# A change to a kernel

A Trainium2 kernel in raw Bass. Each change is traced through the code before it is run; then its result is given, and at the end why.

## The inputs

From the reference program:

~~~python
kernel_name = 'mk_metaformer_d2_conv_nchw256_r2_059149'
~~~

The reference program's inputs, by name, type and shape:

~~~text
x: float32 [16, 128, 32, 32]
L0_conv_router_w1: float32 [8, 128]
L0_conv_router_b1: float32 [8]
L0_conv_router_w2: float32 [4, 8]
L0_conv_router_b2: float32 [4]
L0_conv_expert_w: float32 [4, 128, 128, 3, 3]
L0_conv_expert_gn_gamma: float32 [4, 128]
L0_conv_expert_gn_beta: float32 [4, 128]
L0_conv_shared_w: float32 [128, 128]
L0_conv_shared_gn_gamma: float32 [128]
L0_conv_shared_gn_beta: float32 [128]
L0_ffn_router_w: float32 [8, 128]
L0_ffn_w1: float32 [8, 341, 128]
L0_ffn_w2: float32 [8, 128, 341]
L0_ffn_w3: float32 [8, 341, 128]
L1_conv_w1: float32 [128, 128]
L1_conv_b1: float32 [128]
L1_conv_w2: float32 [1152, 128]
L1_conv_b2: float32 [1152]
L1_ffn_gate_w: float32 [128, 8]
L1_ffn_gate_b: float32 [8]
L1_ffn_w1: float32 [8, 128, 512]
L1_ffn_b1: float32 [8, 512]
L1_ffn_w2: float32 [8, 512, 128]
L1_ffn_b2: float32 [8, 128]
~~~

## The kernel

This version passes the check below. Parts that the changes do not touch are left out, as marked.

~~~python
from contextlib import ExitStack
import numpy as np
import concourse.bass as bass
from concourse import mybir
F32 = mybir.dt.float32
F16 = mybir.dt.float16
BF16 = mybir.dt.bfloat16
I32 = mybir.dt.int32
ALU = mybir.AluOpType
ACT = mybir.ActivationFunctionType
AX_X = mybir.AxisListType.X
P = 128
IMAGES, C, H, W = 16, 128, 32, 32
PIX = H * W
TPI = PIX // P
TOKENS = IMAGES * PIX
NT = TOKENS // P
HP, WP = H + 2, W + 2
TAPS = 9
EC = 4
E = 8
HID0, HID0P = 341, 384
NJ0 = HID0P // P
HID1 = 512
NJ1 = HID1 // P
CAP = -(-5 * TOKENS // (4 * E))
TILE = 512
QT = TILE // P
ROW = 132
REG = TOKENS + TILE
SLOTS = E * REG + TILE
TILES0 = 2 * TOKENS // TILE + E
TILES1 = TOKENS // TILE + E
FILL_ID = 65536.0
FLT_MAX = 3.4028234663852886e38
PER_A = 288
PER_C = 98
GN_GROUP = 16
MAGIC = float(0x5F3759DF)
SA, SS, S1, S3, S2, D1, D2 = range(7)
NS = 7
class Img:
    def __init__(self, q, k):
        self.b = q * 2 + k
        self.h = q + k // 2
        self.u = k % 2
        self.q, self.k = q, k
    def __add__(self, d):
        return Img(self.q, self.k + d)
def some(value):
    return not isinstance(value, int) or value > 0
def upto(value, last):
    return min(value, last) if isinstance(value, int) else value
def sweep(eng, n, step, line=None, per=0, first=1):
    for t in range(-1, 2 * first):
        step(Img(t // 2, t % 2))
    if line:
        line.enter(per)
    with eng.Fori(first, n // 2 - 1) as q:
        if line:
            line.next_pass(q - first)
        step(Img(q, 0))
        step(Img(q, 1))
        if line:
            line.end_pass()
    if line:
        line.leave(n // 2 - 1 - first)
    for t in range(n - 2, n + 2):
        step(Img(t // 2, t % 2))
def live(i, n):
    return not isinstance(i.b, int) or 0 <= i.b < n
class Line:
    def __init__(self):
        self.base, self.n = 0, 0
    def step(self):
        self.n += 1
        return self.base + self.n
    def enter(self, per):
        self.start, self.per = self.base + self.n, per
    def next_pass(self, done):
        self.base, self.n = done * self.per + self.start, 0
    def end_pass(self):
        assert self.n == self.per, f"a pass has {self.n} steps"
    def leave(self, passes):
        self.base, self.n = self.start + passes * self.per, 0
def bcast(ap, n):
    return ap.unsqueeze(2).to_broadcast([ap.shape[0], ap.shape[1], n])
def build(nc, a, out):
    slots = nc.dram_tensor("slot_rows", (SLOTS, ROW), F32, kind="Internal").ap()
    back0 = nc.dram_tensor("ffn0_rows", (2 * TOKENS, C), F32, kind="Internal").ap()
    parked = nc.dram_tensor("conv1_weights", (P, (1 + TAPS) * P), F32, kind="Internal").ap()
    back1 = nc.dram_tensor("ffn1_rows", (TOKENS, C), F32, kind="Internal").ap()
    ctx = ExitStack()
    with ctx:
        def sb(name, shape, dt=F32):
            return ctx.enter_context(nc.sbuf_tensor(name, shape, dt))
        sems = {}
        def apart(eng):
            eng.sem_inc(sem("passed_waits"), 1)
        def sem(name):
            if name not in sems:
                sems[name] = ctx.enter_context(nc.semaphore(name))
            return sems[name]
# ... lines 104 to 120 left out
        def carve(tensor):
            used = [0]
            def take(shape, dt=F32):
                n = -(-int(np.prod(shape)) * (2 if dt in (F16, BF16) else 4) // 4)
                ap = tensor[:, used[0]:used[0] + n]
                used[0] += n
                assert used[0] <= tensor.shape[1], (used[0], tensor.shape)
                if dt != F32:
                    ap = ap.bitcast(dt)
                if len(shape) == 2:
                    ap = ap.rearrange("p (a b) -> p a b", a=shape[0])
                elif len(shape) == 3:
                    ap = ap.rearrange("p (a b c) -> p a b c", a=shape[0], b=shape[1])
                return ap
            return take
# ... lines 136 to 208 left out
        diag = tC([TAPS, P])
        cacc = tC([PIX])
        tB = carve(work)
        xt = [tB([QT, ROW]) for _ in range(2)]
        xh = [tB([TILE], F16) for _ in range(2)]
        xl = [tB([TILE], F16) for _ in range(2)]
        sg = [tB([TILE]) for _ in range(2)]
        g32 = [tB([TILE]) for _ in range(4)]
        gh = [tB([NJ1, TILE], F16) for _ in range(2)]
        gl = [tB([NJ1, TILE], F16) for _ in range(2)]
        ysb = tB([TILE])
        yt = [tB([QT, C]) for _ in range(2)]
        idg = [tB([QT, 2]) for _ in range(2)]
        tT = carve(gl[0].rearrange("p j c -> p (j c)").bitcast(F32))
        b_big = tT([TILES0, E])
        b_thr = tT([E, 33])
        tT = carve(gl[1].rearrange("p j c -> p (j c)").bitcast(F32))
        b_one = [tT([TILES0]) for _ in range(4)]
        b_e = [tT([E]) for _ in range(4)]
        tF = carve(work)
        zf = [tF([PIX]) for _ in range(2)]
        rep = tF([PIX])
        nn = tF([PIX])
        finite = tF([PIX], I32)
        ocm = [tF([PIX]) for _ in range(2)]
# ... lines 234 to 249 left out
        VEC = dict(eg=0, eb=4, sg=8, sb=9, cb1=10, fb2=11, rw0=19, rw1=27, fb1=35, end=67)
        def vec(name, i=0, n=1):
            return vecs[:, VEC[name] + i:VEC[name] + i + n]
        psum = ctx.enter_context(nc.psum_tensor("banks", [P, 8, 512], F32))
# ... lines 254 to 275 left out
        NG = len(groups)
        NPL = len(plain)
        LOADS = 35
        @block.sync
        def _(sp):
            sp.wait_ge(sem("stage_zeroed"), 4)
            n = 0
            def load(dst, src, slow=False):
                nonlocal n
                n += 1
                sp.dma_start(dst, src, allow_slow_non_contiguous=slow).then_inc(sem("setup_loaded"), 16)
            load(nat_a, a["L0_conv_expert_w"].rearrange("e o c y x -> o e (c y x)"))
            load(nat_s, a["L0_conv_shared_w"])
# ... lines 289 to 326 left out
            with sp.Fori(1, IMAGES // 2) as q:
                for u in range(2):
                    if some(q * 2 + u - 1):
                        sp.wait_ge(sem("A_residual_read"), q * 2 + u - 1)
                    sp.dma_start(xcm[u], x_img[bass.ds(q * 2 + u, 1)].rearrange("b c n -> (b c) n")).then_inc(sem(f"x_loaded{u}"), 16)
            def tile_loads(p, n, before, choices):
                sp.wait_ge(sem(p + "table_ready"), 1)
                for e in range(E):
                    at_slot = sp.value_load(tail_i[0:1, e:e + 1], min_val=0, max_val=SLOTS - TILE)
                    sp.dma_start(slots[bass.ds(at_slot, TILE), :].rearrange("(q p) c -> p q c", p=P),
                                 fill).then_inc(sem(p + "tails"), 16)
                sp.wait_ge(sem(p + "tails"), 16 * E)
                sp.wait_ge(sem("zeroed"), 16 * (TOKENS // TILE + 1))
                if some(16 * choices * NT):
                    sp.wait_ge(sem(before + "scattered_rows"), 16 * choices * NT)
                def load_tile(i):
                    if some(i.b * 2 - 2):
                        sp.wait_ge(sem(p + "ids_copied"), i.b * 2 - 2)
                    apart(sp)
                    if some(i.b - 1):
                        sp.wait_ge(sem(p + "xt_done"), i.b - 1)
                    apart(sp)
                    row = sp.value_load(tab_i[0:1, 0, bass.ds(i.b, 1)], min_val=0, max_val=SLOTS - TILE)
                    sp.dma_start(xt[i.u], slots[bass.ds(row, TILE), :].rearrange("(q p) c -> p q c", p=P)).then_inc(sem(f"{p}xt_loaded{i.u}"), 16)
                for k in range(2):
                    load_tile(Img(0, k))
                with sp.Fori(1, n // 2) as q:
                    for k in range(2):
                        load_tile(Img(q, k))
            sp.wait_ge(sem("A_conv_done"), 3 * IMAGES)
            sp.dma_start(cw, parked).then_inc(sem("cw_loaded"), 16)
            tile_loads("B_", TILES0, "A_", 2)
            sp.wait_ge(sem("B_scattered"), 16 * QT * TILES0)
            def load_rows(i):
                if some(i.b - 1):
                    sp.wait_ge(sem("C_added"), i.b - 1)
                for k, dst in ((0, ya), (1, yb)):
                    src = back0[bass.ds(i.b * PIX + k * TOKENS, PIX), :]
                    sp.dma_start(dst[i.u], src.rearrange("(t p) c -> p t c", p=P)).then_inc(sem(f"C_rows_loaded{i.u}"), 16)
            for k in range(2):
                load_rows(Img(0, k))
            with sp.Fori(1, IMAGES // 2) as q:
                for k in range(2):
                    load_rows(Img(q, k))
            tile_loads("D_", TILES1, "C_", 1)
            sp.wait_ge(sem("D_scattered"), 16 * QT * TILES1)
            out_img = out.rearrange("b c h w -> b c (h w)")
            def final(i):
                nxt = i
                if live(nxt, IMAGES):
                    if some(nxt.b - 1):
                        sp.wait_ge(sem("F_added"), nxt.b - 1)
                    src = back1[bass.ds(nxt.b * PIX, PIX), :]
                    sp.dma_start(zf[nxt.u].rearrange("p (t c) -> p t c", t=TPI),
                                 src.rearrange("(t p) c -> p t c", p=P)).then_inc(sem(f"F_loaded{nxt.u}"), 16)
                old = i + (-2)
                if live(old, IMAGES):
                    sp.wait_ge(sem("F_out_ready"), old.b + 1)
                    dst = out_img[bass.ds(old.b, 1)].rearrange("b c n -> (b c) n")
                    sp.dma_start(dst, ocm[old.u]).then_inc(sem(f"F_stored{old.u}"), 16)
            sweep(sp, IMAGES, final)
            for u in range(2):
                sp.wait_ge(sem(f"F_stored{u}"), 16 * IMAGES // 2)
        @block.gpsimd
        def _(pool_e):
# ... lines 392 to 396 left out
            pool_e.memset(fill, 0.0).then_inc(sem("pool_steps"), 1)
            pool_e.wait_ge(sem("pool_steps"), line.step())
            pool_e.memset(fill[:, :, C:C + 1], FILL_ID).then_inc(sem("fill_ready"), 1)
            pool_e.memset(ident, 0.0).then_inc(sem("pool_steps"), 1)
            pool_e.wait_ge(sem("pool_steps"), line.step())
            pool_e.affine_select(out=ident, in_=ident, compare_op=ALU.not_equal, fill=1.0, base=0,
                                 pattern=[[-1, P]], channel_multiplier=1).then_inc(sem("pool_steps"), 1)
            pool_e.wait_ge(sem("pool_steps"), line.step())
            pool_e.memset(ones, 1.0).then_inc(sem("const_ready"), 1)
            pool_e.memset(ones_f, 1.0).then_inc(sem("pool_steps"), 1)
            pool_e.wait_ge(sem("pool_steps"), line.step())
            pool_e.affine_select(out=upper, in_=ones_f, compare_op=ALU.is_gt, fill=0.0, base=0,
                                 pattern=[[1, P]], channel_multiplier=-1).then_inc(sem("const_ready"), 1)
            pool_e.memset(group, 1.0 / GN_GROUP).then_inc(sem("pool_steps"), 1)
            pool_e.wait_ge(sem("pool_steps"), line.step())
            pattern = [[-GN_GROUP, P // GN_GROUP], [0, GN_GROUP]]
            pool_e.affine_select(out=group, in_=group, compare_op=ALU.is_ge, fill=0.0, base=0,
                                 pattern=pattern, channel_multiplier=1).then_inc(sem("pool_steps"), 1)
            pool_e.wait_ge(sem("pool_steps"), line.step())
            pattern = [[GN_GROUP, P // GN_GROUP], [0, GN_GROUP]]
            pool_e.affine_select(out=group, in_=group, compare_op=ALU.is_ge, fill=0.0, base=GN_GROUP - 1,
# ... lines 418 to 427 left out
            def scatters(p, i, choices):
                if not live(i, IMAGES):
                    return
                pool_e.wait_ge(sem(p + "slots_known"), i.b + 1)
                if choices == 2:
                    pool_e.wait_ge(sem(p + "rows2_ready"), i.b + 1)
                apart(pool_e)
                for k in range(choices):
                    for tt in range(TPI):
                        pool_e.indirect_dma_start(
                            slots, bass.IndirectOffsetOnAxis(ap=slot_i[:, k, tt:tt + 1], axis=0),
                            rows[k][:, tt, :], None, bounds_check=SLOTS - 1, oob_is_err=False
                        ).then_inc(sem(p + "scattered_rows"), 16)
            def tile_step(p, i, n, dst, limit):
                old = i + (-2)
                if live(old, n):
                    pool_e.wait_ge(sem(p + "yt_ready"), old.b + 1)
                    pool_e.wait_ge(sem(p + "ids_copied"), old.b * 2 + 2)
                    apart(pool_e)
                    for qq in range(QT):
                        pool_e.indirect_dma_start(
                            dst, bass.IndirectOffsetOnAxis(ap=idg[old.u][:, qq, 0:1].bitcast(I32), axis=0),
                            yt[old.u][:, qq, :], None, bounds_check=limit - 1, oob_is_err=False
                        ).then_inc(sem(p + "scattered"), 16)
                if live(i, n):
                    pool_e.wait_ge(sem(f"{p}xt_loaded{i.u}"), i.h * 16 + 16)
                    if some((i.b - 1) * (16 * QT)):
                        pool_e.wait_ge(sem(p + "scattered"), (i.b - 1) * (16 * QT))
                    apart(pool_e)
                    pool_e.tensor_copy(idg[i.u][:, :, 0:1].bitcast(I32), xt[i.u][:, :, C:C + 1]).then_inc(sem(p + "ids_copied"), 1)
                    pool_e.tensor_copy(idg[i.u][:, :, 1:2], xt[i.u][:, :, C + 1:C + 2]).then_inc(sem(p + "ids_copied"), 1)
            sweep(pool_e, IMAGES, lambda i: scatters("A_", i + (-1), 2))
            sweep(pool_e, TILES0, lambda i: tile_step("B_", i, TILES0, back0, 2 * TOKENS), first=2)
            def c_step(i):
                nxt = i + 1
                if live(nxt, IMAGES):
                    pool_e.wait_ge(sem(f"C_rows_loaded{nxt.u}"), nxt.h * 32 + 32)
                    pool_e.tensor_tensor(ya[nxt.u], ya[nxt.u], yb[nxt.u], ALU.add).then_inc(sem("C_y_summed"), 1)
                    pool_e.wait_ge(sem("C_inside"), nxt.b + 1)
                    apart(pool_e)
                    v = vpad[nxt.u]
                    pool_e.tensor_copy(v[:, 0:1, 1:W + 1], v[:, 2:3, 1:W + 1]).then_inc(sem("C_border_rows"), 1)
                    pool_e.tensor_copy(v[:, H + 1:H + 2, 1:W + 1], v[:, H - 1:H, 1:W + 1]).then_inc(sem("C_border_rows"), 1)
                    pool_e.wait_ge(sem("C_border_rows"), nxt.b * 2 + 2)
                    apart(pool_e)
                    pool_e.tensor_copy(v[:, :, 0:1], v[:, :, 2:3]).then_inc(sem("C_border_done"), 1)
                    pool_e.tensor_copy(v[:, :, W + 1:W + 2], v[:, :, W - 1:W]).then_inc(sem("C_border_done"), 1)
                scatters("C_", i + (-1), 1)
            sweep(pool_e, IMAGES, c_step)
            sweep(pool_e, TILES1, lambda i: tile_step("D_", i, TILES1, back1, TOKENS), first=2)
        @block.tensor
        def _(pe):
            pe.wait_ge(sem("pool_steps"), 6)
            pe.wait_ge(sem("const_ready"), 3)
            pe.wait_ge(sem("setup_loaded"), 16 * LOADS)
            pe.transpose(sm_a[:, 0:VEC["end"]], nat_v[0:VEC["end"], :], ident[0:VEC["end"], 0:VEC["end"]])
            pe.transpose(sm_a[0:8, 128:128 + EC], nat_r2[0:EC, :], ident[0:EC, 0:EC]).then_inc(sem("vecs_done"), 1)
            for g, (ins, _) in enumerate(plain):
                for j, x in enumerate(ins):
                    ins_ = pe.transpose(psum[:, g, j * P:(j + 1) * P], x, ident)
                ins_.then_inc(sem("plain_done"), 1)
            pe.wait_ge(sem("max_found"), 1)
# ... lines 490 to 501 left out
            pe.wait_ge(sem("setup_done"), 1)
            def turn(dst, blocks):
                for tt, x in enumerate(blocks):
                    last = pe.transpose(dst[:, tt * P:(tt + 1) * P], x, ident)
                return last
            def three(dst, wh, wl, nh, nl, start, stop):
                pe.matmul(dst, wh, nh, start=start, stop=False)
                pe.matmul(dst, wh, nl, start=False, stop=False)
                return pe.matmul(dst, wl, nh, start=False, stop=stop)
            def route_turn(p, i):
                pe.wait_ge(sem(p + "rows_ready"), i.b + 1)
                turn(tp, [rows[0][:, tt, 0:C] for tt in range(TPI)]).then_inc(sem(p + "nT_done"), 1)
            def logits(p, i, w):
                pe.wait_ge(sem(p + "nT_copied"), i.b + 1)
                if some(i.b):
                    pe.wait_ge(sem(p + "slots_known"), i.b)
                for tt in range(TPI):
                    last = pe.matmul(sm_b[:, tt * E:(tt + 1) * E], nT[:, tt * P:(tt + 1) * P], w, start=True, stop=True)
                last.then_inc(sem(p + "logits_done"), 1)
            def positions(p, i):
                pe.wait_ge(sem(p + "mask_ready"), i.b + 1)
                pos = sm_b[:, 64:64 + TPI * E]
                m = mask.rearrange("p t e -> p (t e)")
                pe.matmul(pos, upper, m, start=True, stop=False)
                for tt in range(TPI - 1):
                    later = mask[:, tt:tt + 1, :].to_broadcast([P, TPI - 1 - tt, E])
                    pe.matmul(pos[:, (tt + 1) * E:].rearrange("p (t e) -> p t e", e=E), ones, later, start=False, stop=False)
                before = msum16.unsqueeze(1).to_broadcast([P, TPI, E])
                pe.matmul(pos.rearrange("p (t e) -> p t e", e=E), ones, before, start=False, stop=True).then_inc(sem(p + "pos_done"), 1)
            def group_mean(i, j):
                n = i.b * 3 + j
                pe.wait_ge(sem("A_gstat"), n + 1)
                if some(n):
                    pe.wait_ge(sem("A_gsb"), n)
                pe.matmul(sm_a[:, 0:2], group, me2[:, (i.u + j) % 2, :], start=True, stop=True).then_inc(sem("A_gn_done"), 1)
# ... lines 537 to 608 left out
            def counts(p):
                pe.wait_ge(sem(p + "msum"), IMAGES)
                pe.matmul(sm_a[:, 32:32 + E], ones, msum16, start=True, stop=True).then_inc(sem(p + "counts_done"), 1)
            def ffn(p, n, nj, gated, w1, w3, w2):
                tbank = [psum[:, 0, :], psum[:, 1, :]]
                ybank, ytbank = psum[:, 6, :], psum[:, 7, :]
                nb = 2 if gated else 4
                def up(i, j, e):
                    c = i.b * nj + j
                    m = (i.u * nj + j) % nb
                    if some(c + 1 - nb):
                        pe.wait_ge(sem(p + ("g_done" if gated else "up_read")), c + 1 - nb)
                    dst = psum[:, 2 + 2 * m, :] if gated else psum[:, 2 + m, :]
                    ws = [x[:, bass.ds(e * (nj * P) + j * P, P)] for x in w1]
                    last = three(dst, *ws, xh[i.u], xl[i.u], True, True)
                    if gated:
                        ws = [x[:, bass.ds(e * (nj * P) + j * P, P)] for x in w3]
                        last = three(psum[:, 3 + 2 * m, :], *ws, xh[i.u], xl[i.u], True, True)
                    last.then_inc(sem(p + "up_done"), 1)
                def step(i):
                    nxt, old, older = i + 1, i + (-1), i + (-2)
                    if live(nxt, n):
                        pe.wait_ge(sem(f"{p}xt_loaded{nxt.u}"), nxt.h * 16 + 16)
                        if some(nxt.b - 1):
                            pe.wait_ge(sem(p + "xl_done"), nxt.b - 1)
                        turn(tbank[nxt.u], [xt[nxt.u][:, qq, 0:C] for qq in range(QT)]).then_inc(sem(p + "xt_done"), 1)
                    if live(i, n):
                        e = pe.value_load(tab_i[0:1, 1, bass.ds(i.b, 1)], min_val=0, max_val=E - 1)
                        pe.wait_ge(sem(p + "xl_done"), i.b + 1)
                        up(i, 0, e)
                    if live(older, n):
                        pe.wait_ge(sem(p + "y_copied"), older.b + 1)
                        if some(older.b):
                            pe.wait_ge(sem(p + "yt_ready"), older.b)
                        turn(ytbank, [ysb[:, qq * P:(qq + 1) * P] for qq in range(QT)]).then_inc(sem(p + "yt_done"), 1)
                    if live(i, n):
                        for j in range(1, nj):
                            up(i, j, e)
                    if live(old, n):
                        f = pe.value_load(tab_i[0:1, 1, bass.ds(old.b, 1)], min_val=0, max_val=E - 1)
                        pe.wait_ge(sem(p + "gl_done"), (old.b + 1) * nj)
                        if some(old.b):
                            pe.wait_ge(sem(p + "y_copied"), old.b)
                        for j in range(nj):
                            ws = [x[:, bass.ds(f * (nj * C) + j * C, C)] for x in w2]
                            last = three(ybank, *ws, gh[old.u][:, j, :], gl[old.u][:, j, :], j == 0, j == nj - 1)
                        last.then_inc(sem(p + "y_done"), 1)
                pe.wait_ge(sem(p + "table_ready"), 1)
                sweep(pe, n, step, first=2)
            counts("A_")
            ffn("B_", TILES0, NJ0, True, (wb1_h, wb1_l), (wb3_h, wb3_l), (wb2_h, wb2_l))
            def tap_half(i, half):
                h0 = half * (H // 2)
                for k in range(TAPS):
                    dy, dx = k // 3, k % 3
                    last = pe.matmul(pair[i.u][:, half * 512:(half + 1) * 512], diag[:, k, :],
                                     vpad[i.u][:, h0 + dy:h0 + dy + H // 2, dx:dx + W],
                                     start=(k == 0), stop=(k == TAPS - 1))
                return last
            def c_step(i):
                old, nxt = i + (-1), i + 1
                if live(old, IMAGES):
                    pe.wait_ge(sem("C_conv_copied"), old.b + 1)
                    if some(old.b):
                        pe.wait_ge(sem("C_nT_copied"), old.b)
                    turn(tp, [cacc[:, tt * P:(tt + 1) * P] for tt in range(TPI)]).then_inc(sem("C_tok_done"), 1)
                if live(nxt, IMAGES):
                    pe.wait_ge(sem("C_ntm"), nxt.b + 1)
                    if some(nxt.b - 1):
                        pe.wait_ge(sem("C_tok_added"), nxt.b - 1)
                    turn(tp, [ntm[:, tt, :] for tt in range(TPI)]).then_inc(sem("C_cm_done"), 1)
                if live(i, IMAGES):
                    pe.wait_ge(sem("C_diag"), i.b + 1)
                    pe.wait_ge(sem("C_border_done"), i.b * 2 + 2)
                    if some(i.b - 1):
                        pe.wait_ge(sem("C_conv_copied"), i.b - 1)
                    tap_half(i, 0)
                if live(old, IMAGES):
                    pe.wait_ge(sem("C_inside"), upto(old.b + 3, IMAGES))
                    route_turn("C_", old)
                if live(nxt, IMAGES):
                    pe.wait_ge(sem("C_inside"), nxt.b + 1)
                    if some(nxt.b):
                        pe.wait_ge(sem("C_wd_read"), nxt.b)
                    pe.matmul(sm_a[:, 0:1], cw[:, 0:P], pool[:, nxt.u, :], start=True, stop=True).then_inc(sem("C_h_done"), 1)
                if live(i, IMAGES):
                    tap_half(i, 1).then_inc(sem("C_conv_done"), 1)
                if live(old, IMAGES):
                    logits("C_", old, gate1_w)
                if live(nxt, IMAGES):
                    pe.wait_ge(sem("C_gelu"), nxt.b + 1)
                    for k in range(TAPS):
                        last = pe.matmul(sm_a[:, 8 + k:9 + k], cw[:, (1 + k) * P:(2 + k) * P], hg, start=True, stop=True)
                    last.then_inc(sem("C_wd_done"), 1)
                if live(old, IMAGES):
                    positions("C_", old)
# ... lines 705 to 708 left out
            def f_step(i):
                if live(i, IMAGES):
                    pe.wait_ge(sem("F_added"), i.b + 1)
                    if some(i.b - 1):
                        pe.wait_ge(sem("F_out_ready"), i.b - 1)
                    turn(pair[i.u], [osum[i.u][:, tt * P:(tt + 1) * P] for tt in range(TPI)]).then_inc(sem("F_turned"), 1)
            sweep(pe, IMAGES, f_step)
        @block.scalar
        def _(act):
# ... lines 718 to 720 left out
            for g, (ins, dst) in enumerate(plain):
                act.wait_ge(sem("plain_done"), g + 1)
                act.activation(dst, psum[:, g, 0:len(ins) * P], ACT.Copy).then_inc(sem("plain_copied"), 1)
            act.wait_ge(sem("scale_ready"), 1)
            for nat, s, hi in ((nat_d1.rearrange("p e f -> p (e f)"), D1, wd1_h), (nat_d2.rearrange("p e j c -> p (e j c)"), D2, wd2_h)):
# ... lines 726 to 729 left out
            def route_copy(p, i, choices):
                if choices == 2:
                    act.wait_ge(sem(p + "rows_ready"), i.b + 1)
                    act.activation(rows[1][:, :, 0:C], rows[0][:, :, 0:C], ACT.Copy).then_inc(sem(p + "rows2_ready"), 1)
                act.wait_ge(sem(p + "nT_done"), i.b + 1)
                act.activation(nT, tp, ACT.Copy).then_inc(sem(p + "nT_copied"), 1)
            def route_exp(p, i):
                act.wait_ge(sem(p + "shifted"), i.b + 1)
                act.activation(r8[1], r8[0], ACT.Exp).then_inc(sem(p + "exped"), 1)
            def a_silu(i, j):
                n = i.b * 3 + j
                act.wait_ge(sem("A_gsb"), n + 1)
                if some(n - 1):
                    act.wait_ge(sem("A_acc"), n - 1)
                par = (i.u + j) % 2
                act.activation(act_o[par], pair[par], ACT.Silu, scale=gsb[:, par, 0:1], bias=gsb[:, par, 1:2]).then_inc(sem("A_silu"), 1)
            def a_step(i):
# ... lines 747 to 751 left out
                if live(old, IMAGES):
                    act.wait_ge(sem("A_tok_done"), old.b + 1)
                    dst = tokens[:, bass.ds(old.b * TPI, TPI), :]
                    act.activation(dst, tp_tok, ACT.Copy).then_inc(sem("A_tok_copied"), 1)
                if live(nxt, IMAGES):
                    act.wait_ge(sem("A_cm_done"), nxt.b + 1)
# ... lines 758 to 776 left out
            def ffn(p, n, nj, gated, out_scale):
                nb = 2 if gated else 4
                def step(i):
                    nxt, old, older = i + 1, i + (-1), i + (-2)
                    if live(older, n):
                        act.wait_ge(sem(p + "y_done"), older.b + 1)
                        if some(older.b):
                            act.wait_ge(sem(p + "yt_done"), older.b)
                        if gated:
                            act.activation(ysb, psum[:, 6, :], ACT.Copy, scale=out_scale).then_inc(sem(p + "y_copied"), 1)
                        else:
                            f = act.value_load(tab_i[0:1, 1, bass.ds(older.b, 1)], min_val=0, max_val=E - 1)
                            act.activation(ysb, psum[:, 6, :], ACT.Identity, scale=out_scale,
                                           bias=vecs[:, bass.ds(f + VEC["fb2"], 1)]).then_inc(sem(p + "y_copied"), 1)
                    if live(nxt, n):
                        act.wait_ge(sem(p + "xt_done"), nxt.b + 1)
                        if some((nxt.b - 1) * nj):
                            act.wait_ge(sem(p + "up_done"), (nxt.b - 1) * nj)
                        act.activation(xh[nxt.u], psum[:, nxt.u, :], ACT.Copy).then_inc(sem(p + "xh_done"), 1)
                    if live(i, n):
                        if not gated:
                            e = act.value_load(tab_i[0:1, 1, bass.ds(i.b, 1)], min_val=0, max_val=E - 1)
                        for j in range(nj):
                            c = i.b * nj + j
                            m = (i.u * nj + j) % nb
                            act.wait_ge(sem(p + "up_done"), c + 1)
                            if gated:
                                if some(c - 1):
                                    act.wait_ge(sem(p + "g_done"), c - 1)
                                act.activation(sg[m], psum[:, 2 + 2 * m, :], ACT.Silu, scale=scale[:, S1:S1 + 1]).then_inc(sem(p + "silu"), 1)
                                if j:
                                    high(i, j - 1, c - 1)
                            else:
                                if some(c + 1 - nj):
                                    act.wait_ge(sem(p + "gl_done"), c + 1 - nj)
                                act.activation(g32[j], psum[:, 2 + m, :], ACT.Relu,
                                               bias=b1s[:, bass.ds(e * nj + j, 1)]).then_inc(sem(p + "up_read"), 1)
                        if gated:
                            high(i, nj - 1, i.b * nj + nj - 1)
                def high(i, j, c):
                    act.wait_ge(sem(p + "g_done"), c + 1)
                    if some(i.b - 1):
                        act.wait_ge(sem(p + "y_done"), i.b - 1)
                    act.activation(gh[i.u][:, j, :], g32[j], ACT.Copy).then_inc(sem(p + "gh_done"), 1)
                sweep(act, n, step, first=2)
            ffn("B_", TILES0, NJ0, True, y0_scale)
            def c_step(i):
                old, nxt = i + (-1), i + 1
                if live(nxt, IMAGES):
                    act.wait_ge(sem("C_cm_done"), nxt.b + 1)
                    if some(nxt.b - 1):
                        act.wait_ge(sem("C_conv_done"), nxt.b - 1)
                    act.activation(vpad[nxt.u][:, 1:H + 1, 1:W + 1], tp.rearrange("p (h w) -> p h w", h=H), ACT.Copy,
                                   accum_out=pool[:, nxt.u, :]).then_inc(sem("C_inside"), 1)
                if live(old, IMAGES):
                    route_copy("C_", old, 1)
                if live(nxt, IMAGES):
                    act.wait_ge(sem("C_h_done"), nxt.b + 1)
                    act.activation(hg, sm_a[:, 0:1], ACT.Gelu, scale=1.0 / PIX, bias=vec("cb1")).then_inc(sem("C_gelu"), 1)
                if live(i, IMAGES):
                    act.wait_ge(sem("C_conv_done"), i.b + 1)
                    if some(i.b):
                        act.wait_ge(sem("C_tok_done"), i.b)
                    act.activation(cacc, pair[i.u], ACT.Copy).then_inc(sem("C_conv_copied"), 1)
                if live(old, IMAGES):
                    route_exp("C_", old)
            sweep(act, IMAGES, c_step)
            ffn("D_", TILES1, NJ1, False, y1_scale)
            def f_step(i):
                if live(i, IMAGES):
                    act.wait_ge(sem("F_turned"), i.b + 1)
                    if some(i.h * 16):
                        act.wait_ge(sem(f"F_stored{i.u}"), i.h * 16)
                    act.activation(ocm[i.u], pair[i.u], ACT.Copy).then_inc(sem("F_out_ready"), 1)
            sweep(act, IMAGES, f_step)
        @block.vector
        def _(dve):
            L = Line()
            def rsqrt(r, v, tmp):
                dve.tensor_scalar(r.bitcast(I32), v.bitcast(I32), -0.5, MAGIC, ALU.mult, ALU.add).then_inc(sem("dve_steps"), 1)
                dve.wait_ge(sem("dve_steps"), L.step())
                for _ in range(3):
                    dve.scalar_tensor_tensor(out=tmp, in0=r, scalar=-0.5, in1=r, op0=ALU.mult, op1=ALU.mult).then_inc(sem("dve_steps"), 1)
                    dve.wait_ge(sem("dve_steps"), L.step())
                    dve.tensor_tensor(tmp, tmp, v, ALU.mult).then_inc(sem("dve_steps"), 1)
                    dve.wait_ge(sem("dve_steps"), L.step())
                    dve.scalar_tensor_tensor(out=r, in0=tmp, scalar=1.5, in1=r, op0=ALU.add, op1=ALU.mult).then_inc(sem("dve_steps"), 1)
                    dve.wait_ge(sem("dve_steps"), L.step())
# ... lines 865 to 879 left out
            dve.wait_ge(sem("dve_steps"), L.step())
            dve.tensor_scalar(m, m, 1e-30, None, ALU.max).then_inc(sem("dve_steps"), 1)
            dve.wait_ge(sem("dve_steps"), L.step())
            dve.tensor_scalar(mi, mi, 0x7F800000, None, ALU.bitwise_and).then_inc(sem("dve_steps"), 1)
            dve.wait_ge(sem("dve_steps"), L.step())
            dve.tensor_scalar(sc, m, 2.0, None, ALU.mult).then_inc(sem("dve_steps"), 1)
            dve.wait_ge(sem("dve_steps"), L.step())
            dve.tensor_scalar(si.bitcast(I32), sc.bitcast(I32), -1.0, float(0x7F000000), ALU.mult, ALU.add).then_inc(sem("dve_steps"), 1)
            dve.wait_ge(sem("dve_steps"), L.step())
            dve.tensor_scalar(spread[0:NS, 0:NS], ident[0:NS, 0:NS], sc, None, ALU.mult).then_inc(sem("dve_steps"), 1)
# ... lines 890 to 894 left out
            def s_(c):
                return scale[:, c:c + 1]
# ... lines 897 to 1132 left out
            def a_step(i):
# ... lines 1134 to 1138 left out
                if live(nxt, IMAGES):
                    dve.wait_ge(sem("A_xt_done"), nxt.b + 1)
                    token_stats(lambda tt: tp_tok[:, tt, :], 1e-6)
                    for tt in range(TPI):
                        last = dve.tensor_scalar(ntm[:, tt, :], tp_tok[:, tt, :], mv8[:, tt, 0:1], rs8[:, tt:tt + 1], ALU.subtract, ALU.mult)
                    last.then_inc(sem("A_ntm"), 1)
                if live(old, IMAGES):
                    group_affine(old, 2)
# ... lines 1147 to 1161 left out
                if live(nxt, IMAGES):
                    dve.wait_ge(sem("A_h8"), nxt.b + 1)
                    dve.tensor_scalar(hb[0:8, nxt.u, :], ones_f[0:8, :], h8[0:8, nxt.u, :], None, ALU.mult).then_inc(sem("A_hb"), 1)
                if live(old, IMAGES):
                    route_choose("A_", old, 2)
# ... lines 1167 to 1169 left out
            def table(p, src, limit):
                dve.wait_ge(sem(src + "counts_done"), 1)
                one = slice(0, 1)
                cnt, til, cum, ones8 = (x[one] for x in b_e)
                big, thr = b_big[one], b_thr[one]
                o1, o2, o3, o4 = (x[one] for x in b_one)
                dve.tensor_scalar(cnt, sm_a[one, 32:32 + E], float(limit), None, ALU.min).then_inc(sem("dve_steps"), 1)
                dve.wait_ge(sem("dve_steps"), L.step())
                dve.tensor_tensor(ones8, cnt, first_slot[one, 0, :], ALU.add).then_inc(sem("dve_steps"), 1)
                dve.wait_ge(sem("dve_steps"), L.step())
                dve.tensor_copy(tail_i[one], ones8).then_inc(sem("dve_steps"), 1)
                dve.wait_ge(sem("dve_steps"), L.step())
                dve.tensor_tensor(thr, bcast(cnt, 33), iota_j[one].unsqueeze(1).to_broadcast([1, E, 33]), ALU.is_gt).then_inc(sem("dve_steps"), 1)
                dve.wait_ge(sem("dve_steps"), L.step())
                dve.tensor_reduce(til, thr, AX_X, ALU.add).then_inc(sem("dve_steps"), 1)
                dve.wait_ge(sem("dve_steps"), L.step())
                dve.memset(ones8, 1.0).then_inc(sem("dve_steps"), 1)
                dve.wait_ge(sem("dve_steps"), L.step())
                dve.tensor_tensor_scan(cum, ones8, til, 0.0, ALU.mult, ALU.add).then_inc(sem("dve_steps"), 1)
                dve.wait_ge(sem("dve_steps"), L.step())
                dve.tensor_tensor(big, bcast(iota_i[one], E), cum.unsqueeze(1).to_broadcast([1, TILES0, E]), ALU.is_ge).then_inc(sem("dve_steps"), 1)
                dve.wait_ge(sem("dve_steps"), L.step())
                dve.tensor_reduce(o1, big, AX_X, ALU.add).then_inc(sem("dve_steps"), 1)
                dve.wait_ge(sem("dve_steps"), L.step())
                dve.tensor_tensor(big, big, til.unsqueeze(1).to_broadcast([1, TILES0, E]), ALU.mult).then_inc(sem("dve_steps"), 1)
                dve.wait_ge(sem("dve_steps"), L.step())
                dve.tensor_reduce(o2, big, AX_X, ALU.add).then_inc(sem("dve_steps"), 1)
                dve.wait_ge(sem("dve_steps"), L.step())
                dve.tensor_tensor(o3, iota_i[one], o2, ALU.subtract).then_inc(sem("dve_steps"), 1)
                dve.wait_ge(sem("dve_steps"), L.step())
                dve.tensor_scalar(o3, o3, float(TILE), None, ALU.mult).then_inc(sem("dve_steps"), 1)
                dve.wait_ge(sem("dve_steps"), L.step())
                dve.scalar_tensor_tensor(out=o4, in0=o1, scalar=float(REG), in1=o3, op0=ALU.mult, op1=ALU.add).then_inc(sem("dve_steps"), 1)
                dve.wait_ge(sem("dve_steps"), L.step())
                dve.tensor_scalar(tab_i[one, 0, :], o4, float(E * REG), None, ALU.min).then_inc(sem("dve_steps"), 1)
                dve.wait_ge(sem("dve_steps"), L.step())
                dve.tensor_scalar(tab_i[one, 1, :], o1, float(E - 1), None, ALU.min).then_inc(sem(p + "table_ready"), 1)
            def ffn(p, n, nj, gated, per):
                def low(i, j):
                    c = i.b * nj + j
                    if gated:
                        dve.wait_ge(sem(p + "gh_done"), c + 1)
                    dve.tensor_tensor(gl[i.u][:, j, :], g32[j], gh[i.u][:, j, :], ALU.subtract).then_inc(sem(p + "gl_done"), 1)
                def step(i):
                    nxt, older = i + 1, i + (-2)
                    if live(nxt, n):
                        dve.wait_ge(sem(p + "xh_done"), nxt.b + 1)
                        dve.tensor_tensor(xl[nxt.u], psum[:, nxt.u, :], xh[nxt.u], ALU.subtract).then_inc(sem(p + "xl_done"), 1)
                    for j in range(nj):
                        if live(i, n):
                            c = i.b * nj + j
                            m = (i.u * nj + j) % 2
                            if gated:
                                dve.wait_ge(sem(p + "silu"), c + 1)
                                if some(c + 1 - nj):
                                    dve.wait_ge(sem(p + "gl_done"), c + 1 - nj)
                                dve.scalar_tensor_tensor(out=g32[j], in0=psum[:, 3 + 2 * m, :], scalar=scale[:, NS + S1:NS + S1 + 1],
                                                         in1=sg[m], op0=ALU.mult, op1=ALU.mult).then_inc(sem(p + "g_done"), 1)
                                if j:
                                    low(i, j - 1)
                            else:
                                dve.wait_ge(sem(p + "up_read"), c + 1)
                                if some(i.b - 1):
                                    dve.wait_ge(sem(p + "y_done"), i.b - 1)
                                dve.tensor_copy(gh[i.u][:, j, :], g32[j]).then_inc(sem("dve_steps"), 1)
                                dve.wait_ge(sem("dve_steps"), L.step())
                                low(i, j)
                        if j == 0 and live(older, n):
                            dve.wait_ge(sem(p + "yt_done"), older.b + 1)
                            dve.wait_ge(sem(p + "ids_copied"), older.b * 2 + 2)
                            gate = idg[older.u][:, :, 1:2].to_broadcast([P, QT, C])
                            dve.tensor_tensor(yt[older.u], psum[:, 7, :].rearrange("p (q c) -> p q c", q=QT), gate, ALU.mult).then_inc(sem(p + "yt_ready"), 1)
                    if live(i, n) and gated:
                        low(i, nj - 1)
                sweep(dve, n, step, L, per, first=2)
            table("B_", "A_", TOKENS)
            ffn("B_", TILES0, NJ0, True, 0)
            dve.memset(msum, 0.0).then_inc(sem("dve_steps"), 1)
            dve.wait_ge(sem("dve_steps"), L.step())
            dve.memset(msum16, 0.0).then_inc(sem("dve_steps"), 1)
            dve.wait_ge(sem("dve_steps"), L.step())
            dve.tensor_copy(idf, iota_t).then_inc(sem("dve_steps"), 1)
            dve.wait_ge(sem("dve_steps"), L.step())
            def c_step(i):
                old, nxt = i + (-1), i + 1
                if live(old, IMAGES):
                    dve.wait_ge(sem("C_tok_done"), old.b + 1)
                    dst = tokens[:, bass.ds(old.b * TPI, TPI), :]
                    dve.tensor_tensor(dst, dst, tp_tok, ALU.add).then_inc(sem("C_tok_added"), 1)
                if live(nxt, IMAGES):
                    dve.wait_ge(sem("C_y_summed"), nxt.b + 1)
                    base = nxt.b * TPI
                    dst = tokens[:, bass.ds(base, TPI), :]
                    dve.tensor_tensor(dst, dst, ya[nxt.u], ALU.add).then_inc(sem("C_added"), 1)
                    dve.wait_ge(sem("C_added"), nxt.b + 1)
                    tok = lambda tt: tokens[:, bass.ds(base + tt, 1), :].rearrange("p a c -> p (a c)")
                    token_stats(tok, 1e-6)
                    for tt in range(TPI):
                        last = dve.tensor_scalar(ntm[:, tt, :], tok(tt), mv8[:, tt, 0:1], rs8[:, tt:tt + 1], ALU.subtract, ALU.mult)
                    last.then_inc(sem("C_ntm"), 1)
                if live(old, IMAGES):
                    route_rows("C_", old, 1)
                    route_choose("C_", old, 1)
                if live(nxt, IMAGES):
                    dve.wait_ge(sem("C_wd_done"), nxt.b + 1)
                    dve.tensor_tensor(wd, sm_a[:, 8:8 + TAPS], b2_taps, ALU.add).then_inc(sem("dve_steps"), 1)
                    dve.wait_ge(sem("dve_steps"), L.step())
                    dve.sem_inc(sem("C_wd_read"), 1)
                    if some(nxt.b):
                        dve.wait_ge(sem("C_conv_done"), nxt.b)
                    dve.tensor_tensor(diag, ident.unsqueeze(1).to_broadcast([P, TAPS, P]), bcast(wd, P), ALU.mult).then_inc(sem("C_diag"), 1)
            sweep(dve, IMAGES, c_step, L, PER_C)
            table("D_", "C_", CAP)
            ffn("D_", TILES1, NJ1, False, 2 * NJ1)
            def f_step(i):
                if not live(i, IMAGES):
                    return
                z = zf[i.u]
                dve.wait_ge(sem(f"F_loaded{i.u}"), i.h * 16 + 16)
                if some(i.b):
                    dve.wait_ge(sem("F_added"), i.b)
                dve.tensor_scalar(rep, z, FLT_MAX, 1e4, ALU.is_gt, ALU.mult).then_inc(sem("dve_steps"), 1)
                dve.wait_ge(sem("dve_steps"), L.step())
                dve.tensor_scalar(nn, z, -FLT_MAX, 1e4, ALU.is_lt, ALU.mult).then_inc(sem("dve_steps"), 1)
                dve.wait_ge(sem("dve_steps"), L.step())
                dve.tensor_tensor(rep, rep, nn, ALU.subtract).then_inc(sem("dve_steps"), 1)
                dve.wait_ge(sem("dve_steps"), L.step())
                dve.tensor_scalar(finite, z, 0.0, 0.0, ALU.mult, ALU.is_equal).then_inc(sem("dve_steps"), 1)
                dve.wait_ge(sem("dve_steps"), L.step())
                apart(dve)
                dve.copy_predicated(rep, finite, z).then_inc(sem("dve_steps"), 1)
                dve.wait_ge(sem("dve_steps"), L.step())
                if some(i.b - 1):
                    dve.wait_ge(sem("F_turned"), i.b - 1)
                dve.tensor_tensor(osum[i.u].rearrange("p (t c) -> p t c", t=TPI), tokens[:, bass.ds(i.b * TPI, TPI), :],
                                  rep.rearrange("p (t c) -> p t c", t=TPI), ALU.add).then_inc(sem("F_added"), 1)
            sweep(dve, IMAGES, f_step, L, 10)
_INS = ['x', 'L0_conv_router_w1', 'L0_conv_router_b1', 'L0_conv_router_w2', 'L0_conv_router_b2', 'L0_conv_expert_w',
# ... lines 1308 to 1310 left out
def kernel(**inputs):
# ... lines 1312 to 1315 left out
    for name in _INS:
        x = np.ascontiguousarray(inputs[name])
        arrays[f"in_{name}"] = x
        aps[name] = nc.dram_tensor(f"in_{name}", x.shape, mybir.dt.from_np(x.dtype), kind="ExternalInput").ap()
    out = nc.dram_tensor("out_image", (IMAGES, C, H, W), F32, kind="ExternalOutput").ap()
# ... lines 1321 to 1324 left out
~~~

## The check

Each version is built for the chip and then run in the instruction-level simulator with its race detector on. The run must end, and the outputs must be finite and agree with the reference within bounds. A version can fail by a data race, a semaphore race, a deadlock, NaN or inf, wrong values, a read of memory that it has not written, or a refusal by the build. The simulator fills memory that was never written with NaN and refuses most reads of bytes that still belong to an earlier tile.

## Change 1, to the kernel above

~~~diff
--- before.py
+++ after.py
@@ -40,33 +40,35 @@
 SA, SS, S1, S3, S2, D1, D2 = range(7)
 NS = 7
 class Img:
-    def __init__(self, q, k):
-        self.b = q * 2 + k
-        self.h = q + k // 2
+    def __init__(self, q, k, per=2):
+        self.b = q * per + k
+        self.h = q * (per // 2) + k // 2
         self.u = k % 2
-        self.q, self.k = q, k
+        self.v = k % 4
+        self.w = q + k // 4
+        self.q, self.k, self.per = q, k, per
     def __add__(self, d):
-        return Img(self.q, self.k + d)
+        return Img(self.q, self.k + d, self.per)
 def some(value):
     return not isinstance(value, int) or value > 0
 def upto(value, last):
     return min(value, last) if isinstance(value, int) else value
-def sweep(eng, n, step, line=None, per=0, first=1):
-    for t in range(-1, 2 * first):
-        step(Img(t // 2, t % 2))
+def sweep(eng, n, step, line=None, count=0, per=2):
+    for t in range(-1, per):
+        step(Img(t // per, t % per, per))
     if line:
-        line.enter(per)
-    with eng.Fori(first, n // 2 - 1) as q:
+        line.enter(count)
+    with eng.Fori(1, n // per - 1) as q:
         if line:
-            line.next_pass(q - first)
-        step(Img(q, 0))
-        step(Img(q, 1))
+            line.next_pass(q - 1)
+        for k in range(per):
+            step(Img(q, k, per))
         if line:
             line.end_pass()
     if line:
-        line.leave(n // 2 - 1 - first)
-    for t in range(n - 2, n + 2):
-        step(Img(t // 2, t % 2))
+        line.leave(n // per - 2)
+    for t in range(n - per, n + 2):
+        step(Img(t // per, t % per, per))
 def live(i, n):
     return not isinstance(i.b, int) or 0 <= i.b < n
 class Line:
@@ -218,7 +220,7 @@
         gl = [tB([NJ1, TILE], F16) for _ in range(2)]
         ysb = tB([TILE])
         yt = [tB([QT, C]) for _ in range(2)]
-        idg = [tB([QT, 2]) for _ in range(2)]
+        idg = [tB([QT, 2]) for _ in range(4)]
         tT = carve(gl[0].rearrange("p j c -> p (j c)").bitcast(F32))
         b_big = tT([TILES0, E])
         b_thr = tT([E, 33])
@@ -356,7 +358,8 @@
             sp.wait_ge(sem("A_conv_done"), 3 * IMAGES)
             sp.dma_start(cw, parked).then_inc(sem("cw_loaded"), 16)
             tile_loads("B_", TILES0, "A_", 2)
-            sp.wait_ge(sem("B_scattered"), 16 * QT * TILES0)
+            for v in range(4):
+                sp.wait_ge(sem(f"B_scattered{v}"), 16 * QT * TILES0 // 4)
             def load_rows(i):
                 if some(i.b - 1):
                     sp.wait_ge(sem("C_added"), i.b - 1)
@@ -369,7 +372,8 @@
                 for k in range(2):
                     load_rows(Img(q, k))
             tile_loads("D_", TILES1, "C_", 1)
-            sp.wait_ge(sem("D_scattered"), 16 * QT * TILES1)
+            for v in range(4):
+                sp.wait_ge(sem(f"D_scattered{v}"), 16 * QT * TILES1 // 4)
             out_img = out.rearrange("b c h w -> b c (h w)")
             def final(i):
                 nxt = i
@@ -439,25 +443,26 @@
                             rows[k][:, tt, :], None, bounds_check=SLOTS - 1, oob_is_err=False
                         ).then_inc(sem(p + "scattered_rows"), 16)
             def tile_step(p, i, n, dst, limit):
+                if live(i, n):
+                    pool_e.wait_ge(sem(f"{p}xt_loaded{i.u}"), i.h * 16 + 16)
+                    apart(pool_e)
+                    if some(i.w):
+                        pool_e.wait_ge(sem(f"{p}scattered{i.v}"), i.w * (16 * QT))
+                    apart(pool_e)
+                    pool_e.tensor_copy(idg[i.v][:, :, 0:1].bitcast(I32), xt[i.u][:, :, C:C + 1]).then_inc(sem(p + "ids_copied"), 1)
+                    pool_e.tensor_copy(idg[i.v][:, :, 1:2], xt[i.u][:, :, C + 1:C + 2]).then_inc(sem(p + "ids_copied"), 1)
                 old = i + (-2)
                 if live(old, n):
+                    pool_e.wait_ge(sem(p + "ids_copied"), old.b * 2 + 2)
                     pool_e.wait_ge(sem(p + "yt_ready"), old.b + 1)
-                    pool_e.wait_ge(sem(p + "ids_copied"), old.b * 2 + 2)
                     apart(pool_e)
                     for qq in range(QT):
                         pool_e.indirect_dma_start(
-                            dst, bass.IndirectOffsetOnAxis(ap=idg[old.u][:, qq, 0:1].bitcast(I32), axis=0),
+                            dst, bass.IndirectOffsetOnAxis(ap=idg[old.v][:, qq, 0:1].bitcast(I32), axis=0),
                             yt[old.u][:, qq, :], None, bounds_check=limit - 1, oob_is_err=False
-                        ).then_inc(sem(p + "scattered"), 16)
-                if live(i, n):
-                    pool_e.wait_ge(sem(f"{p}xt_loaded{i.u}"), i.h * 16 + 16)
-                    if some((i.b - 1) * (16 * QT)):
-                        pool_e.wait_ge(sem(p + "scattered"), (i.b - 1) * (16 * QT))
-                    apart(pool_e)
-                    pool_e.tensor_copy(idg[i.u][:, :, 0:1].bitcast(I32), xt[i.u][:, :, C:C + 1]).then_inc(sem(p + "ids_copied"), 1)
-                    pool_e.tensor_copy(idg[i.u][:, :, 1:2], xt[i.u][:, :, C + 1:C + 2]).then_inc(sem(p + "ids_copied"), 1)
+                        ).then_inc(sem(f"{p}scattered{old.v}"), 16)
             sweep(pool_e, IMAGES, lambda i: scatters("A_", i + (-1), 2))
-            sweep(pool_e, TILES0, lambda i: tile_step("B_", i, TILES0, back0, 2 * TOKENS), first=2)
+            sweep(pool_e, TILES0, lambda i: tile_step("B_", i, TILES0, back0, 2 * TOKENS), per=4)
             def c_step(i):
                 nxt = i + 1
                 if live(nxt, IMAGES):
@@ -474,7 +479,7 @@
                     pool_e.tensor_copy(v[:, :, W + 1:W + 2], v[:, :, W - 1:W]).then_inc(sem("C_border_done"), 1)
                 scatters("C_", i + (-1), 1)
             sweep(pool_e, IMAGES, c_step)
-            sweep(pool_e, TILES1, lambda i: tile_step("D_", i, TILES1, back1, TOKENS), first=2)
+            sweep(pool_e, TILES1, lambda i: tile_step("D_", i, TILES1, back1, TOKENS), per=4)
         @block.tensor
         def _(pe):
             pe.wait_ge(sem("pool_steps"), 6)
@@ -654,7 +659,7 @@
                             last = three(ybank, *ws, gh[old.u][:, j, :], gl[old.u][:, j, :], j == 0, j == nj - 1)
                         last.then_inc(sem(p + "y_done"), 1)
                 pe.wait_ge(sem(p + "table_ready"), 1)
-                sweep(pe, n, step, first=2)
+                sweep(pe, n, step, per=4)
             counts("A_")
             ffn("B_", TILES0, NJ0, True, (wb1_h, wb1_l), (wb3_h, wb3_l), (wb2_h, wb2_l))
             def tap_half(i, half):
@@ -818,7 +823,7 @@
                     if some(i.b - 1):
                         act.wait_ge(sem(p + "y_done"), i.b - 1)
                     act.activation(gh[i.u][:, j, :], g32[j], ACT.Copy).then_inc(sem(p + "gh_done"), 1)
-                sweep(act, n, step, first=2)
+                sweep(act, n, step, per=4)
             ffn("B_", TILES0, NJ0, True, y0_scale)
             def c_step(i):
                 old, nxt = i + (-1), i + 1
@@ -1204,7 +1209,7 @@
                 dve.tensor_scalar(tab_i[one, 0, :], o4, float(E * REG), None, ALU.min).then_inc(sem("dve_steps"), 1)
                 dve.wait_ge(sem("dve_steps"), L.step())
                 dve.tensor_scalar(tab_i[one, 1, :], o1, float(E - 1), None, ALU.min).then_inc(sem(p + "table_ready"), 1)
-            def ffn(p, n, nj, gated, per):
+            def ffn(p, n, nj, gated, count):
                 def low(i, j):
                     c = i.b * nj + j
                     if gated:
@@ -1237,11 +1242,14 @@
                         if j == 0 and live(older, n):
                             dve.wait_ge(sem(p + "yt_done"), older.b + 1)
                             dve.wait_ge(sem(p + "ids_copied"), older.b * 2 + 2)
-                            gate = idg[older.u][:, :, 1:2].to_broadcast([P, QT, C])
+                            last = older + (-2)
+                            if live(last, n):
+                                dve.wait_ge(sem(f"{p}scattered{last.v}"), (last.w + 1) * (16 * QT))
+                            gate = idg[older.v][:, :, 1:2].to_broadcast([P, QT, C])
                             dve.tensor_tensor(yt[older.u], psum[:, 7, :].rearrange("p (q c) -> p q c", q=QT), gate, ALU.mult).then_inc(sem(p + "yt_ready"), 1)
                     if live(i, n) and gated:
                         low(i, nj - 1)
-                sweep(dve, n, step, L, per, first=2)
+                sweep(dve, n, step, L, count, per=4)
             table("B_", "A_", TOKENS)
             ffn("B_", TILES0, NJ0, True, 0)
             dve.memset(msum, 0.0).then_inc(sem("dve_steps"), 1)
@@ -1280,7 +1288,7 @@
                     dve.tensor_tensor(diag, ident.unsqueeze(1).to_broadcast([P, TAPS, P]), bcast(wd, P), ALU.mult).then_inc(sem("C_diag"), 1)
             sweep(dve, IMAGES, c_step, L, PER_C)
             table("D_", "C_", CAP)
-            ffn("D_", TILES1, NJ1, False, 2 * NJ1)
+            ffn("D_", TILES1, NJ1, False, 4 * NJ1)
             def f_step(i):
                 if not live(i, IMAGES):
                     return
~~~

### Trace

1. The hunks, in order.
- `Img` gains `per`, `v = k % 4` and `w = q + k // 4`. `b` becomes `q*per + k`, and `h` becomes `q*(per//2) + k//2`.
- `sweep` loses `first`. The old `per` (line steps) becomes `count`, and the new `per` is tiles per pass.
- `idg` grows from two buffers to four, in `work`.
- SP waits `B_scattered0..3` and `D_scattered0..3` in place of one semaphore each.
- Pool `tile_step` now copies ids first, into `idg[i.v]`, and then scatters `old` from `idg[old.v]`. Its increments go to `scattered{old.v}`.
- The PE, ACT and DVE `ffn` sweeps and the Pool tile sweeps use `per=4`.
- DVE adds a wait on `scattered{last.v}` before writing `yt`. The D line count goes from `2 * NJ1` to `4 * NJ1`.

2. Do the sweeps visit each tile once? `TILES0` = 2·16384/512 + 8 = 72 and `TILES1` = 32 + 8 = 40; both divide by 4. For 72, the prologue runs t = -1..3. `Fori(1, 17)` gives q = 1..16, so tiles 4..67, and the epilogue runs 68..73. For 40 they are -1..3, 4..35 and 36..41. At t = -1 the object is `Img(-1, 3, 4)`, with b = -4+3 = -1, which `live` rejects. With the default `per=2`, the range is -1..1, the loop 1..n/2-2 and the epilogue n-2..n+1, as with the old `first=1`. Coverage is exact.

3. Are `h`, `u`, `v`, `w` right under offsets? Take the loop object q=1, k=0 (tile 4). `+(-2)` gives k=-2: b=2, u=0, v=2, w=1+(-1)=0, h=2-1=1, all right for tile 2. `+(-4)` gives k=-4: b=0, v=0, w=0. With k=3, `+1` gives k=4: b=8, u=0, v=0, w=2, h=4. `xt_loaded{u}` at `h*16+16` for tile 8 is 80, its fifth load on parity 0. SP's own `Img(q, k)` objects use only `b` and `u` in the loads, with per=2. These indices hold.

4. Does the step line still count? In D each tile issues nj = 4 counted steps, and the pass holds four tiles: 16 = `4 * NJ1`. B has 0, since gated tiles call no `L.step()`. `leave(n // per - 2)` for 40 gives 8, and `Fori(1, 9)` makes 8 passes. The C and F calls pass `PER_C` and 10 positionally into `count`. The A vector sweep call is among left-out lines; it lies outside the diff.

5. Can Pool overwrite ids still in use? The copy for tile i goes to `idg[i.v]`, last used by tile i-4. Tile 0..3: w = 0, no wait. Tile 4: `scattered0` >= 64, the four DMAs of tile 0 at 16 each. Tile 67: w = 16, so `scattered3` >= 1024, covering tiles 3..63. The same semaphore's next increments are tile i's own, issued two steps later, so the wait value is also the most that can have been posted. The DVE read of `idg[..][:, :, 1:2]` for tile i-4 precedes `yt_ready`, which Pool awaited before that scatter. Closed by `if some(i.w): pool_e.wait_ge(...)`.

6. Is `yt` still protected? Formerly Pool waited for all scatters through tile i-2 before copying tile i's ids, and DVE inherited that by `ids_copied`. That protection goes with the removed block: copying tile i now implies only tile i-4 scattered. DVE writes `yt[older.u]`, last read by tile older-2. The new line waits `scattered{last.v}` >= `(last.w + 1) * 64`. Older = 0, 1: `last` is -2, -1, not live, nothing to wait for. Older = 2: `scattered0` >= 64, tile 0. Older = 71: last = 69 (q=17, k=1), `scattered1` >= 18·64 = 1152, its total. Could another tile's increments satisfy it? Tile last+4 = older+2 needs a later `yt_ready`, so no. The Trainium skill's DMA page says that an intermediate count does not show which bytes landed, and asks for one semaphore per in-flight slot; here each awaited value is the complete count so far.

7. Do the two tiles' scatters now in flight collide in `back0` or `back1`? The indirect destinations use ids from the slot rows. The four DMAs of a tile were already mutually unordered over the same destination tensor, and fill ids are 65536, beyond both limits. What makes the real ids distinct is the routing, whose lines are left out but untouched. The consumers wait for all four semaphores: 16·4·72//4 = 1152 in B and 640 in D, equal to 18 and 10 tiles of 64. No read can begin with a scatter unfinished.

8. Does the reversed Pool order make a cycle? Pool step i first needs tile i loaded. SP needs `ids_copied` 2i-2, that is tiles through i-2, already copied by earlier Pool steps, and `xt_done` i-1, the PE turn of tile i-2 in PE step i-3. PE step i-4, before it, turns output tile i-6 and waits for `yt_ready` i-6, meaning tiles through i-7. DVE's write of yt i-7 needs scatter i-9, issued at Pool step i-7. All are earlier than Pool's present position. DVE step s writes tile s-2 and needs scatter s-4, issued at Pool step s-2 after loading s-2, which needs only PE step s-5. At i = n and n+1 Pool only scatters n-2 and n-1. The dependencies run backwards, with no cycle.

9. Are the four copies written before they are read? DVE's gate reads after `ids_copied` 2·older+2, two increments per tile in Pool order. Pool's own scatter waits the same value, and its instructions read what its copies wrote only after that. `xt` columns C and C+1 are covered by `xt_loaded`. SP reuse of `xt[u]` for tile i+2 still waits `ids_copied` 2i+2. Closed by these waits.

10. Does the space hold? `carve(work)` for tB sums, in words, to xt 1056, xh 512, xl 512, sg 1024, g32 2048, gh 2048, gl 2048, ysb 512, yt 1024, idg 32: 10816, up from 10800, so 64 bytes per partition. The width of `work` is left out, so the `take` assertion cannot be evaluated. `idg` is last, so no other tB view moves. The new words could alias other phases' views; tile 2's first B copy follows the tile load, itself behind all A conv and row scatters, and C's row loads follow all B scatters.

11. Builder limits. Six more semaphores are named, against the 256 on the core, of which some are reserved. PE takes more `value_load`s, eight per pass rather than four; how registers are recycled is not printed. DVE now has three waits in succession, as PE already has before `pe.transpose` in setup. No new operand type or engine appears; Pool's copies stay SBUF to SBUF.

12. Forecast: no fault is found on the printed lines. The riskiest access is DVE's `yt` write, whose implicit guard is removed; `dve.wait_ge(sem(f"{p}scattered{last.v}"), (last.w + 1) * (16 * QT))` closes it. The remaining doubt is the unseen `work` width and register use. A pass is expected.

Verdict before the run: it passes the check (chance of passing: 83 in 100).

### Result

The version passed the check.

## Why change 1 passed

A near version failed with a semaphore race:

~~~text
SemaphoreRace: Pool (I-1119) waits for semaphore $120 B_scattered >= 64, which can be met by Pool (I-1069) (incremented it to 16), Pool (I-1072) (incremented it to 32), Pool (I-1075) (incremented it to 48), Pool (I-1078) (incremented it to 64) and also by Pool (I-1089) (incremented it to 80), Pool (I-1092) (incremented it to 96), Pool (I-1095) (incremented it to 112), Pool (I-1098) (incremented it to 128): on hardware the wait may pass after either.
~~~

From that version to this one (the hunks that bear on the fault; 2 others are left out):

~~~diff
--- before.py
+++ after.py
@@ -46,4 +46,5 @@
         self.u = k % 2
         self.v = k % 4
+        self.w = q + k // 4
         self.q, self.k, self.per = q, k, per
     def __add__(self, d):
@@ -444,6 +447,6 @@
                     pool_e.wait_ge(sem(f"{p}xt_loaded{i.u}"), i.h * 16 + 16)
                     apart(pool_e)
-                    if some(i.b - 3):
-                        pool_e.wait_ge(sem(p + "scattered"), (i.b - 3) * (16 * QT))
+                    if some(i.w):
+                        pool_e.wait_ge(sem(f"{p}scattered{i.v}"), i.w * (16 * QT))
                     apart(pool_e)
                     pool_e.tensor_copy(idg[i.v][:, :, 0:1].bitcast(I32), xt[i.u][:, :, C:C + 1]).then_inc(sem(p + "ids_copied"), 1)
@@ -458,5 +461,5 @@
                             dst, bass.IndirectOffsetOnAxis(ap=idg[old.v][:, qq, 0:1].bitcast(I32), axis=0),
                             yt[old.u][:, qq, :], None, bounds_check=limit - 1, oob_is_err=False
-                        ).then_inc(sem(p + "scattered"), 16)
+                        ).then_inc(sem(f"{p}scattered{old.v}"), 16)
             sweep(pool_e, IMAGES, lambda i: scatters("A_", i + (-1), 2))
             sweep(pool_e, TILES0, lambda i: tile_step("B_", i, TILES0, back0, 2 * TOKENS), per=4)
@@ -1240,6 +1243,7 @@
                             dve.wait_ge(sem(p + "yt_done"), older.b + 1)
                             dve.wait_ge(sem(p + "ids_copied"), older.b * 2 + 2)
-                            if some(older.b - 1):
-                                dve.wait_ge(sem(p + "scattered"), (older.b - 1) * (16 * QT))
+                            last = older + (-2)
+                            if live(last, n):
+                                dve.wait_ge(sem(f"{p}scattered{last.v}"), (last.w + 1) * (16 * QT))
                             gate = idg[older.v][:, :, 1:2].to_broadcast([P, QT, C])
                             dve.tensor_tensor(yt[older.u], psum[:, 7, :].rearrange("p (q c) -> p q c", q=QT), gate, ALU.mult).then_inc(sem(p + "yt_ready"), 1)
~~~

It holds because each `idg` buffer has its own completion count. Reordering Pool puts the id copies ahead of the scatter, and waiting only for tile i-4, the buffer's last user, lets two tiles' scatters be in flight when Pool reaches that wait.

In the near version, tile 4's wait was `(i.b - 3) * (16 * QT)` = 64 on one `B_scattered`. Tiles 0 and 1 had by then issued eight DMAs, up to 128. The message lists the four increments to 16..64 and also those to 80..128. Tile 1's completions could therefore fill the 64 while tile 0's scatter still read `idg[0]`. Matching those ids to tiles 0 and 1 is likely, from issue order.

Now `.then_inc(sem(f"{p}scattered{old.v}"), 16)` and the wait `i.w * (16 * QT)` count only tiles of that buffer. Tile 4 awaits 64 on `scattered0`, where only tile 0 has posted; tile 4's own increments come later on Pool. The DVE wait before the `yt` write, `(last.w + 1) * (16 * QT)`, is complete in the same way, since tile `older+2` scatters only after a later `yt_ready`.

The older kernel's single semaphore was safe: its wait `(i.b - 1) * (16 * QT)` equalled everything issued. The message names the ambiguous wait and the two sets of increments that can meet it; the Trainium skill's DMA page asks for one semaphore per in-flight slot, which is one cure. Chip behaviour: not run.

The trace in hindsight. The forecast was right. Step 5 decided it: the awaited value "is also the most that can have been posted", which is exactly what the near version lacked. Step 6 does the same for `yt` and applies the one-semaphore-per-slot rule.

A phrase in step 8 is false: loading s-2 "needs only PE step s-5". SP also waits for `ids_copied` at 2(s-2)-2 = 2s-6, Pool's copies through tile s-4. Those are earlier, so the no-cycle finding stands.

The run settles the doubts of steps 10 and 11 for the build: `work` was wide enough and registers sufficed. Step 7's distinct ids rested on left-out routing lines.

To carry over. When a reordering lets more than one DMA group be in flight at a wait, check whether each increment on that semaphore that the awaited value does not count is ordered after the wait or after the increments it counts; if not, give each slot its own semaphore.
